# A change to a kernel

A Trainium2 kernel in raw Bass. Each change is traced through the code before it is run; then its result is given, and at the end why.

## The inputs

From the reference program:

~~~python
kernel_name = 'mk_adaln_ffn_d1_seqx_r8_d6c93b'
~~~

The reference program's inputs, by name, type and shape:

~~~text
x: float32 [8, 128, 128]
itok_B_0_8: int32 [8]
L0_cond_W1: float32 [10, 128, 32]
L0_cond_b1: float32 [10, 32]
L0_cond_W2: float32 [10, 32, 128]
L0_cond_b2: float32 [10, 128]
L0_cond_gamma: float32 [10, 128]
L0_cond_beta: float32 [10, 128]
L0_ffn_router_w: float32 [8, 128]
L0_ffn_expert_gate: float32 [8, 128, 256]
L0_ffn_expert_up: float32 [8, 128, 256]
L0_ffn_expert_down: float32 [8, 256, 128]
L0_ffn_shared_gate: float32 [128, 256]
L0_ffn_shared_up: float32 [128, 256]
L0_ffn_shared_down: float32 [256, 128]
~~~

## The kernel

This version passes the check below. Parts that the changes do not touch are left out, as marked.

~~~python
from contextlib import ExitStack
import concourse.bass as bass
from concourse import mybir
from concourse.alu_op_type import AluOpType as ALU
P = 128
F32 = mybir.dt.float32
BF16 = mybir.dt.bfloat16
I32 = mybir.dt.int32
U32 = mybir.dt.uint32
ACT = mybir.ActivationFunctionType
AX_X = mybir.AxisListType.X
LN_EPS = 1e-5
def adaln_moe_kernel(nc, x, ids, w1, b1, w2, b2, gamma, beta, router_w,
                     expert_gate, expert_up, expert_down, shared_gate, shared_up, shared_down, out):
    B, S, H = x.shape
    L, _, A = w1.shape
    E, _, FF = expert_gate.shape
    K2 = FF // P
    T = B * S
    assert S == P and H == P and K2 == 2
    GROUPS = 2
    GB = B // GROUPS
# ... lines 23 to 29 stand in the diff
    slots_x = nc.dram_tensor("slots_x", (TILES * P, ROW), F32, kind="Internal").ap()
    slots_r = nc.dram_tensor("slots_r", (TILES * P, H), F32, kind="Internal").ap()
    out_rows = out.rearrange("b s h -> (b s) h")
    with ExitStack() as ctx:
        def sb(name, shape, dt=F32):
            return ctx.enter_context(nc.sbuf_tensor(name, shape, dt))
        def sem(name):
            return ctx.enter_context(nc.semaphore(name))
        bank = [ctx.enter_context(nc.psum_tensor(f"bank{i}", [P, 512], F32)) for i in range(8)]
        ident = sb("ident", [P, P])
# ... lines 40 to 49 stand in the diff
        x_tok = sb("x_tok", [P, B, H])
        ids_sb = sb("ids_sb", [L, B], I32)
        w1_all = sb("w1_all", [P, L, A])
        w2_all = sb("w2_all", [A + 1, L, H])
        b1_rows = sb("b1_rows", [L, A])
        gamma_rows = sb("gamma_rows", [L, H])
        beta_rows = sb("beta_rows", [L, H])
        rw_rows = sb("rw_rows", [E, H])
        gu_sh = sb("gu_sh", [P, 2, FF])
        down_sh = sb("down_sh", [P, K2, H])
        gu_ex = sb("gu_ex", [P, E, 2 * FF])
        down_ex = sb("down_ex", [P, E, K2, H])
        lang_hot = sb("lang_hot", [L, B])
        params = sb("params", [P, 3 * B + E])
        w1_sel = sb("w1_sel", [P, B, A])
        xT = sb("xT", [P, B, S])
        hT = sb("hT", [A + 1, B, S])
        stats = sb("stats", [P, B, 6])
        mv = sb("mv", [P, B, 2])
        std = sb("std", [P, B])
        eps = sb("eps", [P, 1])
        rstd = sb("rstd", [P, B])
        z = sb("z", [P, B, H])
        nT = sb("nT", [P, B, S])
        top = sb("top", [P, B])
        half_tanh = sb("half_tanh", [P, B])
        score = sb("score", [P, B])
        is_top = sb("is_top", [P, B, E])
        ranked = sb("ranked", [P, B, E])
# ... lines 79 to 85 stand in the diff
        slot_fix = sb("slot_fix", [P, B])
# ... lines 87 to 94 stand in the diff
        x_rows = sb("x_rows", [P, B, ROW])
        sg = sb("sg", [P, 2, 512])
        hs = sb("hs", [P, K2, T])
        r_rows = sb("r_rows", [P, B, H])
        slot_x = sb("slot_x", [P, TILES, ROW])
        slot_r = sb("slot_r", [P, TILES, H])
# ... lines 101 to 103 left out
        ehT = sb("ehT", [P, 2, K2, P])
        y = sb("y", [P, TILES, H])
        x_in = [sem(f"x_in{i}") for i in range(2)]
        ids_in, b1_in, w1_in, w2_in, par_in = sem("ids_in"), sem("b1_in"), sem("w1_in"), sem("w2_in"), sem("par_in")
        sh_in, gu_in, down_in = sem("sh_in"), sem("gu_in"), sem("down_in")
        pool_const, dve_const = sem("pool_const"), sem("dve_const")
        lang_hot_done, params_ps, params_done = sem("lang_hot_done"), sem("params_ps"), sem("params_done")
        w1_even, w1_odd, xT_ps, xT_done = sem("w1_even"), sem("w1_odd"), sem("xT_ps"), sem("xT_done")
        hT_ps, hT_even, hT_odd, v_ps = sem("hT_ps"), sem("hT_even"), sem("hT_odd"), sem("v_ps")
        stats_done, mv_done, std_done, rstd_done = sem("stats_done"), sem("mv_done"), sem("std_done"), sem("rstd_done")
# ... lines 114 to 120 stand in the diff
        fill_x, fill_r, x_out, r_out = sem("fill_x"), sem("fill_r"), sem("x_out"), sem("r_out")
        sg_ps, su_ps, sg_done, hs_done = sem("sg_ps"), sem("su_ps"), sem("sg_done"), sem("hs_done")
        sd_ps, r_done = sem("sd_ps"), sem("r_done")
        PIECES = [(E, E + 1), (E + 1, E + RARE), (0, 3), (3, E), (E + RARE, TILES)]
        slot_x_in = [sem(f"slot_x_in{i}") for i in range(len(PIECES))]
        slot_r_in = [sem(f"slot_r_in{i}") for i in range(len(PIECES))]
        class Run:
            def __init__(self, name, tiles, lag):
# ... lines 129 to 132 left out
                self.exT_ps, self.exT_done = sem(f"{name}_exT_ps"), sem(f"{name}_exT_done")
                self.gu_ps, self.eg_done, self.eh_done = sem(f"{name}_gu_ps"), sem(f"{name}_eg_done"), sem(f"{name}_eh_done")
                self.ehT_ps, self.ehT_done = sem(f"{name}_ehT_ps"), sem(f"{name}_ehT_done")
                self.y_ps, self.y_copied = sem(f"{name}_y_ps"), sem(f"{name}_y_copied")
                self.y_done, self.y_out = sem(f"{name}_y_done"), sem(f"{name}_y_out")
        rare = Run("rare", list(range(E + RARE, TILES)), lag=2)
# ... lines 139 to 149 stand in the diff
            return bk[0:A, at * S:(at + 1) * S]
        def load_numbers(engine, row, n, high):
            values = []
            for i in range(0, n, 4):
                regs = [engine.alloc_register(f"{row.name}_{k}") for k in range(i, min(i + 4, n))]
                engine.reg_load(regs, row[0:1, i:i + len(regs)])
                values += [engine.snap(r, min_val=0, max_val=high) for r in regs]
# ... lines 157 to 159 left out
        def _(sp):
            xr = x.rearrange("b s h -> s b h")
            sp.dma_start(x_tok[:, 0:GB, :], xr[:, 0:GB, :]).then_inc(x_in[0], 16)
            sp.dma_start(ids_sb[:], ids.rearrange("(a b) -> a b", a=1).to_broadcast([L, B])).then_inc(ids_in, 16)
            sp.dma_start(x_tok[:, GB:B, :], xr[:, GB:B, :]).then_inc(x_in[1], 16)
# ... lines 165 to 167 left out
            sp.dma_start(gamma_rows[:], gamma).then_inc(par_in, 16)
            sp.dma_start(beta_rows[:], beta).then_inc(par_in, 16)
            sp.dma_start(rw_rows[:], router_w).then_inc(par_in, 16)
            sp.dma_start(gu_sh[:, 0, :], shared_gate).then_inc(sh_in, 16)
            sp.dma_start(gu_sh[:, 1, :], shared_up).then_inc(sh_in, 16)
            sp.dma_start(down_sh[:], shared_down.rearrange("(k p) h -> p k h", p=P)).then_inc(sh_in, 16)
            sp.wait_ge(dve_const, 3)
            sp.dma_start(slots_x.rearrange("(j p) w -> p j w", p=P),
                         empty_row[:].unsqueeze(1).to_broadcast([P, TILES, ROW])).then_inc(fill_x, 16)
            sp.dma_start(slots_r.rearrange("(j p) h -> p j h", p=P),
                         empty_row[:, 0:H].unsqueeze(1).to_broadcast([P, TILES, H])).then_inc(fill_r, 16)
# ... lines 179 to 190 left out
        def _(pool):
            nc.gpsimd.memset(ident[:], 0.0).then_inc(pool_const, 1)
            pool.wait_ge(pool_const, 1)
            nc.gpsimd.affine_select(out=ident[:], in_=ident[:], compare_op=ALU.not_equal, fill=1.0, base=0,
                                    pattern=[[-1, P]], channel_multiplier=1).then_inc(pool_const, 1)
            nc.gpsimd.iota(lang_no[:], [[0, 1]], base=0, channel_multiplier=1,
                           allow_small_or_imprecise_dtypes=True).then_inc(pool_const, 1)
            pool.wait_ge(ids_in, 16)
            lang = load_numbers(nc.gpsimd, ids_sb, B, L - 1)
            pool.wait_ge(w1_in, 16)
# ... lines 201 to 225 stand in the diff
                    in_=x_rows[:, b, :], in_offset=None).then_inc(x_out, 16)
            pool.wait_ge(fill_r, 16)
            for b in range(B):
                pool.wait_ge(r_done, b + 1)
                nc.gpsimd.indirect_dma_start(
                    out=slots_r, out_offset=bass.IndirectOffsetOnAxis(ap=slot[:, b:b + 1], axis=0),
                    in_=r_rows[:, b, :], in_offset=None).then_inc(r_out, 16)
            def tiles_out(run):
                for i, tile in enumerate(run.tiles):
                    pool.wait_ge(slot_x_in[piece_of(tile)], 16)
                    pool.wait_ge(run.y_done, i + 1)
                    nc.gpsimd.indirect_dma_start(
                        out=out_rows,
                        out_offset=bass.IndirectOffsetOnAxis(ap=slot_x[:, tile, H:H + 1].bitcast(U32), axis=0),
# ... lines 240 to 248 left out
        def _(pe):
            def keep_warm(n, blocks=4):
                for _ in range(n):
                    nc.tensor.matmul(bank[7][:, 0:blocks * P], warm[:], warm[:].unsqueeze(1).to_broadcast([P, blocks, P]),
                                     start=True, stop=True)
            pe.wait_ge(warm_set, 1)
            keep_warm(8)
            pe.wait_ge(pool_const, 2)
            for g in range(GROUPS):
                pe.wait_ge(x_in[g], 16)
                for b in range(g * GB, (g + 1) * GB):
                    last = nc.tensor.transpose(bank[g][:, (b % GB) * S:(b % GB + 1) * S], x_tok[:, b, :], ident[:])
                last.then_inc(xT_ps, 1)
            lang = load_numbers(nc.tensor, ids_sb, B, L - 1)
            for g in range(GROUPS):
                pe.wait_ge(xT_done, g + 1)
                for b in [*range(g * GB, (g + 1) * GB, 2), *range(g * GB + 1, (g + 1) * GB, 2)]:
                    pe.wait_ge(w1_odd if b % 2 else w1_even, b // 2 + 1)
                    last = nc.tensor.matmul(h_place(b), w1_sel[:, b, :], xT[:, b, :], start=True, stop=True)
                    if b % GB >= GB - 2:
                        last.then_inc(hT_ps, 1)
                if g == 0:
                    pe.wait_ge(b1_in, 16)
                    pe.wait_ge(lang_hot_done, 1)
                    nc.tensor.matmul(bank[0][0:A, 2 * B:3 * B], b1_rows[:], lang_hot[:], start=True, stop=True
                                     ).then_inc(params_ps, 1)
            pe.wait_ge(w2_in, 32)
            pe.wait_ge(dve_const, 1)
            for g in range(GROUPS):
                for b in range(g * GB, (g + 1) * GB):
                    nc.tensor.matmul(bank[4 + g][:, (b % GB) * H:(b % GB + 1) * H], xT[:, b, :], ident[:],
                                     start=(b % GB == 0), stop=False, skip_group_check=True)
                for b in range(g * GB, (g + 1) * GB):
                    pe.wait_ge(hT_odd if b % 2 else hT_even, b // 2 + 1)
                    last = nc.tensor.matmul(bank[4 + g][:, (b % GB) * H:(b % GB + 1) * H], hT[:, b, :],
# ... lines 284 to 306 stand in the diff
                if i >= 2:
                    pe.wait_ge(hs_done, i - 1)
                nc.tensor.matmul(bank[SH_BANKS[k][u]][:, 0:(b - a) * S], gu_sh[:, u, k * P:(k + 1) * P],
# ... lines 310 to 367 stand in the diff
                    shared_up(K2 * (s + 1), 0)
                    shared_up(K2 * (s + 1), 1)
                shared_down(s)
                if s + 1 < len(SEGMENTS):
                    shared_up(K2 * (s + 1) + 1, 0)
                    shared_up(K2 * (s + 1) + 1, 1)
            def expert_tiles(run, expert):
                def turn_x(i):
# ... lines 376 to 378 left out
                    nc.tensor.transpose(bank[EX_X[i % 2]][:, 0:P], slot_x[:, run.tiles[i], 0:H], ident[:]
                                        ).then_inc(run.exT_ps, 1)
                def gate_up(i):
# ... lines 382 to 384 left out
                    if i < run.over:
                        last = nc.tensor.matmul(bank[EX_GU[i % 2]][:], exT[:, i % 2, :],
                                                gu_ex[:, bass.ds(expert[i], 1), :], start=True, stop=True)
                    else:
                        for k in range(2 * K2):
                            last = nc.tensor.matmul(bank[EX_GU[i % 2]][:, k * P:(k + 1) * P],
                                                    gu_ex[:, expert[i], k * P:(k + 1) * P], exT[:, i % 2, :],
                                                    start=True, stop=True)
                    last.then_inc(run.gu_ps, 1)
                def turn_h(i):
# ... lines 395 to 397 left out
                    for k in range(K2):
                        last = nc.tensor.transpose(bank[EX_H[i % 2]][:, k * P:(k + 1) * P],
                                                   eh[:, i % 3, k * P:(k + 1) * P], ident[:])
                    last.then_inc(run.ehT_ps, 1)
                def down(i):
# ... lines 403 to 408 left out
                    for k in range(K2):
                        hidden = ehT[:, i % 2, k, :] if i < run.over else eh[:, i % 3, k * P:(k + 1) * P]
                        last = nc.tensor.matmul(bank[EX_Y[i % 2]][:, 0:H], hidden,
                                                down_ex[:, bass.ds(expert[i], 1), k, :],
                                                start=(k == 0), stop=(k == K2 - 1))
                    last.then_inc(run.y_ps, 1)
                turn_x(0)
                for i in range(run.n + 2):
# ... lines 417 to 419 left out
                        down(i - 2)
                    if i < run.n:
                        gate_up(i)
                    if 0 <= i - 2 < run.over:
# ... lines 424 to 430 stand in the diff
            pe.wait_ge(down_in, 16)
            with nc.tensor.If(rare_in_use(nc.tensor)):
                expert_tiles(rare, expert[RARE:])
                pe.wait_ge(rare.y_copied, rare.n)
            keep_warm(8)
            expert_tiles(main, expert[:RARE] + list(range(E)))
        @block.scalar
        def _(act):
            act.dma_start(w1_all[:], w1.rearrange("l h a -> h l a")).then_inc(w1_in, 16)
            act.wait_ge(warm_set, 2)
            nc.scalar.activation(std[:, 0:1], eps[:], ACT.Sqrt)
            for g in range(GROUPS):
                act.wait_ge(xT_ps, g + 1)
                nc.scalar.activation(xT[:, g * GB:(g + 1) * GB, :], bank[g][:], ACT.Copy).then_inc(xT_done, 1)
            act.wait_ge(params_done, 1)
            for g in range(GROUPS):
                act.wait_ge(hT_ps, 2 * g + 1)
# ... lines 448 to 465 stand in the diff
                if i >= 2:
                    act.wait_ge(hs_done, i - 1)
# ... lines 468 to 481 stand in the diff
                    act.wait_ge(run.exT_ps, i + 1)
                    if i >= 2:
                        act.wait_ge(run.gu_ps, i - 1)
                    nc.scalar.activation(exT[:, i % 2, :], bank[EX_X[i % 2]][:, 0:P], ACT.Copy).then_inc(run.exT_done, 1)
                x_evacuate(0)
                for i in range(run.n):
# ... lines 488 to 492 left out
                    nc.scalar.activation(eg[:, i % 2, :], bank[EX_GU[i % 2]][:, 0:FF], ACT.Silu).then_inc(run.eg_done, 1)
# ... lines 494 to 498 left out
        def _(dve):
            nc.vector.memset(warm[:], 0.0).then_inc(warm_set, 1)
            nc.vector.memset(eps[:], LN_EPS).then_inc(warm_set, 1)
# ... lines 502 to 504 left out
            nc.vector.memset(empty_row[:, H:ROW].bitcast(I32), NO_TOKEN).then_inc(dve_const, 1)
            nc.vector.memset(ones[:], 1.0).then_inc(dve_const, 1)
            dve.wait_ge(ids_in, 16)
            dve.wait_ge(pool_const, 3)
            nc.vector.tensor_scalar(lang_hot[:], ids_sb[:], lang_no[0:L, :], None, ALU.is_equal).then_inc(lang_hot_done, 1)
# ... lines 510 to 513 left out
            dve.wait_ge(params_ps, 1)
            nc.vector.tensor_copy(params[0:A, 2 * B:3 * B], bank[0][0:A, 2 * B:3 * B]).then_inc(params_done, 1)
            dve.wait_ge(params_done, 1)
            for g in range(GROUPS):
                dve.wait_ge(hT_ps, 2 * g + 2)
                for b in range(g * GB + 1, (g + 1) * GB, 2):
                    nc.vector.tensor_scalar(hT[0:A, b, :], h_place(b), params[0:A, 2 * B + b:2 * B + b + 1], 0.0,
                                            ALU.add, ALU.max).then_inc(hT_odd, 1)
            def statistics(g):
                dve.wait_ge(v_ps, g + 1)
                for b in range(g * GB, (g + 1) * GB):
                    nc.vector.bn_stats(stats[:, b, :], bank[4 + g][:, (b % GB) * H:(b % GB + 1) * H]
                                       ).then_inc(stats_done, 1)
# ... lines 527 to 552 stand in the diff
                dve.wait_ge(su_ps, i + 1)
                nc.vector.tensor_tensor(hs[:, k, a * S:b * S], sg[:, i % 2, 0:(b - a) * S],
                                        bank[SH_BANKS[k][1]][:, 0:(b - a) * S], ALU.mult).then_inc(hs_done, 1)
# ... lines 556 to 609 stand in the diff
                residual(s)
            def expert_tiles(run):
                def gated(i):
                    dve.wait_ge(run.eg_done, i + 1)
                    if i >= 3:
                        dve.wait_ge(run.ehT_ps if i - 3 < run.over else run.y_ps, i - 2)
                    nc.vector.tensor_tensor(eh[:, i % 3, :], eg[:, i % 2, :], bank[EX_GU[i % 2]][:, FF:2 * FF],
                                            ALU.mult).then_inc(run.eh_done, 1)
                def y_copy(i):
                    dve.wait_ge(run.y_ps, i + 1)
                    nc.vector.tensor_copy(y[:, run.tiles[i], :], bank[EX_Y[i % 2]][:, 0:H]).then_inc(run.y_copied, 1)
                def add_r(i):
# ... lines 622 to 624 left out
                    nc.vector.tensor_tensor(y[:, tile, :], y[:, tile, :], slot_r[:, tile, :], ALU.add
# ... lines 626 to 664 left out
~~~

## The check

Each version is built for the chip and then run in the instruction-level simulator with its race detector on. The run must end, and the outputs must be finite and agree with the reference within bounds. A version can fail by a data race, a semaphore race, a deadlock, NaN or inf, wrong values, a read of memory that it has not written, or a refusal by the build. The simulator fills memory that was never written with NaN and refuses most reads of bytes that still belong to an earlier tile. The race detector takes semaphore waits and drains, with what follows from them, as order. Queue order serves between TensorE's matmuls and transposes, except in the row-tile case below; on another engine it does not order a compute instruction's write after an earlier compute instruction's read, whatever the distance. It also counts as data races, when nothing orders them, two engines on one PSUM bank and 32-partition quadrant, reads included; two matmuls from different row tiles of one tiling mode into one bank and quadrant; and two Pool instructions in which different Q7 cores both read or both write the same 16 partitions, the cores being counted from each operand's start partition. A wait on an engine's compute instruction covers its earlier compute instructions. Most reads of SBUF or PSUM bytes last written under another tensor's name are refused, padding included.

## Change 1, to the kernel above

~~~diff
--- before.py
+++ after.py
@@ -23,7 +23,10 @@
     OVER = (T - P) // P
     TILES = E + OVER
     RARE = 4
-    COUNT = 2 * E
+    FIRST, KEPT, USED = 0, E, 2 * E
+    AGAIN = 2 * E + 1
+    ALL = AGAIN + E
+    COUNT = ALL + 1
     ROW = H + 1
     SEGMENTS = [(0, 4), (4, B)]
     NO_TOKEN = 4 * T
@@ -40,10 +43,12 @@
         tri = sb("tri", [P, P], BF16)
         ones = sb("ones", [P, P], BF16)
         rev = sb("rev", [P, E])
-        before = sb("before", [E, E + 1], BF16)
-        behind = sb("behind", [1, E + 1], BF16)
+        from_first = sb("from_first", [E, ALL], BF16)
+        from_all = sb("from_all", [E, E + 1], BF16)
+        behind = sb("behind", [1, E], BF16)
         thresholds = sb("thresholds", [E, OVER])
         bounds = sb("bounds", [1, OVER, E - 1])
+        steps = sb("steps", [1, OVER])
         warm = sb("warm", [P, P], BF16)
         lang_no = sb("lang_no", [P, 1])
         empty_row = sb("empty_row", [P, ROW])
@@ -79,7 +84,7 @@
         first = sb("first", [P, B])
         hot = sb("hot", [P, B, E], BF16)
         over_k = sb("over_k", [E, OVER])
-        over_n = sb("over_n", [E, 1], BF16)
+        over_n = sb("over_n", [E, GROUPS], BF16)
         base = sb("base", [P, B])
         place_hot = sb("place_hot", [P, B, E])
         place = sb("place", [P, B])
@@ -87,8 +92,17 @@
         shift_hot = sb("shift_hot", [P, B, E])
         shift = sb("shift", [P, B])
         shifted = sb("shifted", [P, B])
+        table = sb("table", [P, AGAIN])
+        pair_hot = sb("pair_hot", [P, GB, 2, E])
+        pair = sb("pair", [P, GB, 2])
+        beyond = sb("beyond", [P, GB])
+        slot_near = sb("slot_near", [P, GB])
         slot = sb("slot", [P, B], U32)
-        past = sb("past", [1, OVER, E - 1])
+        starts = sb("starts", [1, E])
+        starts_kept = sb("starts_kept", [1, E])
+        past = sb("past", [1, OVER, 2, E - 1])
+        past_sum = sb("past_sum", [1, OVER])
+        own = sb("own", [1, OVER])
         over_ex_f = sb("over_ex_f", [1, OVER])
         over_size = sb("over_size", [1, 1], I32)
         over_ex = sb("over_ex", [1, OVER], I32)
@@ -114,7 +128,8 @@
         z_done, zT_ps = sem("z_done"), sem("zT_ps")
         nT_act, nT_dve = sem("nT_act"), sem("nT_dve")
         logits_ps, top_done, tanh_done, score_done = sem("logits_ps"), sem("top_done"), sem("tanh_done"), sem("score_done")
-        route, hot_done, pos_ps, pos_read = sem("route"), sem("hot_done"), sem("pos_ps"), sem("pos_read")
+        route = [sem(f"route{g}") for g in range(GROUPS)]
+        hot_done, pos_ps, pos_read, table_done = sem("hot_done"), sem("pos_ps"), sem("pos_read"), sem("table_done")
         count_ps, over_n_done, shift_ps, warm_set = sem("count_ps"), sem("over_n_done"), sem("shift_ps"), sem("warm_set")
         slot_done, over_ex_done = sem("slot_done"), sem("over_ex_done")
         n_ps, scaled = sem("n_ps"), sem("scaled")
@@ -139,11 +154,12 @@
         main = Run("main", list(range(E, E + RARE)) + list(range(E)), lag=4)
         def rare_in_use(engine):
             engine.wait_ge(over_ex_done, 2)
-            return engine.value_load(over_size[0:1, 0:1], min_val=-P, max_val=P * (OVER - 1)) > P * (RARE - 1)
+            return engine.value_load(over_size[0:1, 0:1], min_val=0, max_val=P * OVER) > P * RARE
         def piece_of(j):
             return next(i for i, (a, b) in enumerate(PIECES) if a <= j < b)
         EX_X, EX_GU, EX_H, EX_Y = (2, 5), (0, 1), (4, 7), (3, 6)
-        SH_BANKS = [(4, 7), (0, 1)]
+        NUM = (2, 5)
+        SH_BANKS = [(0, 7), (1, 2)]
         def h_place(b):
             bk = bank[(2, 3, 6, 7)[2 * (b // GB) + b % 2]]
             at = (b % GB) // 2
@@ -201,25 +217,42 @@
             for b in range(0, B, 2):
                 nc.gpsimd.tensor_copy(w1_sel[:, b:b + 1, :], w1_all[:, bass.ds(lang[b], 1), :]).then_inc(w1_even, 1)
             nc.gpsimd.memset(tri[:], 1.0).then_inc(pool_const, 1)
-            nc.gpsimd.memset(before[:], float(P)).then_inc(pool_const, 1)
-            pool.wait_ge(pool_const, 5)
+            nc.gpsimd.memset(from_first[:, FIRST:E], float(P)).then_inc(pool_const, 1)
+            nc.gpsimd.memset(from_first[:, KEPT:KEPT + E], 0.0).then_inc(pool_const, 1)
+            nc.gpsimd.memset(from_first[:, USED:USED + 1], float(P)).then_inc(pool_const, 1)
+            nc.gpsimd.memset(from_first[:, AGAIN:ALL], -float(P)).then_inc(pool_const, 1)
+            nc.gpsimd.memset(from_all[:], float(P)).then_inc(pool_const, 1)
+            pool.wait_ge(pool_const, 9)
             nc.gpsimd.affine_select(out=tri[:], in_=tri[:], compare_op=ALU.is_gt, fill=0.0, base=0,
                                     pattern=[[1, P]], channel_multiplier=-1).then_inc(pool_const, 1)
-            nc.gpsimd.affine_select(out=before[:], in_=before[:], compare_op=ALU.is_gt, fill=0.0, base=0,
+            nc.gpsimd.affine_select(out=from_first[:, FIRST:E], in_=from_first[:, FIRST:E], compare_op=ALU.is_gt,
+                                    fill=0.0, base=0, pattern=[[1, E]], channel_multiplier=-1).then_inc(pool_const, 1)
+            nc.gpsimd.affine_select(out=from_first[:, KEPT:KEPT + E], in_=from_first[:, KEPT:KEPT + E],
+                                    compare_op=ALU.not_equal, fill=float(P), base=0, pattern=[[1, E]],
+                                    channel_multiplier=-1).then_inc(pool_const, 1)
+            nc.gpsimd.affine_select(out=from_first[:, AGAIN:ALL], in_=from_first[:, AGAIN:ALL], compare_op=ALU.is_gt,
+                                    fill=float(P), base=0, pattern=[[1, E]], channel_multiplier=-1).then_inc(pool_const, 1)
+            pool.wait_ge(pool_const, 13)
+            nc.gpsimd.affine_select(out=from_first[:, AGAIN:ALL], in_=from_first[:, AGAIN:ALL],
+                                    compare_op=ALU.not_equal, fill=0.0, base=0, pattern=[[1, E]],
+                                    channel_multiplier=-1).then_inc(pool_const, 1)
+            nc.gpsimd.affine_select(out=from_all[:], in_=from_all[:], compare_op=ALU.is_gt, fill=0.0, base=0,
                                     pattern=[[1, E + 1]], channel_multiplier=-1).then_inc(pool_const, 1)
             nc.gpsimd.iota(rev[:], [[-1, E]], base=E, channel_multiplier=0,
                            allow_small_or_imprecise_dtypes=True).then_inc(pool_const, 1)
-            nc.gpsimd.iota(behind[:], [[-P, E + 1]], base=P * (E - 1), channel_multiplier=0,
+            nc.gpsimd.iota(behind[:], [[-P, E]], base=P * (E - 1), channel_multiplier=0,
                            allow_small_or_imprecise_dtypes=True).then_inc(pool_const, 1)
             nc.gpsimd.iota(thresholds[:], [[P, OVER]], base=P, channel_multiplier=0,
                            allow_small_or_imprecise_dtypes=True).then_inc(pool_const, 1)
             nc.gpsimd.iota(bounds[:], [[P, OVER], [-P, E - 1]], base=P * (E - 2), channel_multiplier=0,
                            allow_small_or_imprecise_dtypes=True).then_inc(pool_const, 1)
+            nc.gpsimd.iota(steps[:], [[P, OVER]], base=0, channel_multiplier=0,
+                           allow_small_or_imprecise_dtypes=True).then_inc(pool_const, 1)
             nc.gpsimd.iota(x_rows[:, :, H].bitcast(I32), [[P, B]], base=0, channel_multiplier=1).then_inc(pool_const, 1)
-            pool.wait_ge(pool_const, 12)
+            pool.wait_ge(pool_const, 21)
             pool.wait_ge(fill_x, 16)
-            pool.wait_ge(slot_done, 1)
             for b in range(B):
+                pool.wait_ge(slot_done, b // GB + 1)
                 pool.wait_ge(scaled, b + 1)
                 nc.gpsimd.indirect_dma_start(
                     out=slots_x, out_offset=bass.IndirectOffsetOnAxis(ap=slot[:, b:b + 1], axis=0),
@@ -284,23 +317,25 @@
                                             w2_all[:, bass.ds(lang[b], 1), :], start=False, stop=(b % GB == GB - 1),
                                             skip_group_check=True)
                 last.then_inc(v_ps, 1)
-            pe.wait_ge(par_in, 48)
+                if g == 0:
+                    pe.wait_ge(par_in, 48)
+                    pe.wait_ge(xT_done, 2)
+                    nc.tensor.matmul(bank[1][:, 0:B], gamma_rows[:], lang_hot[:], start=True, stop=True)
+                    nc.tensor.matmul(bank[1][:, B:2 * B], beta_rows[:], lang_hot[:], start=True, stop=True)
+                    nc.tensor.transpose(bank[1][:, 3 * B:3 * B + E], rw_rows[:], ident[0:E, 0:E]).then_inc(params_ps, 1)
+            keep_warm(1)
             pe.wait_ge(params_done, 1)
-            nc.tensor.matmul(bank[1][:, 0:B], gamma_rows[:], lang_hot[:], start=True, stop=True)
-            nc.tensor.matmul(bank[1][:, B:2 * B], beta_rows[:], lang_hot[:], start=True, stop=True)
-            nc.tensor.transpose(bank[1][:, 3 * B:3 * B + E], rw_rows[:], ident[0:E, 0:E]).then_inc(params_ps, 1)
-            keep_warm(8)
             def turn_z(b, at):
                 pe.wait_ge(z_done, b + 1)
                 return nc.tensor.transpose(at, z[:, b, :], ident[:])
-            def router(g):
-                for b in range(g * GB, (g + 1) * GB):
+            def router(first, end):
+                for b in range(first, end):
                     if b in (4, 5):
                         pe.wait_ge(nT_dve, b - 3)
                     else:
                         pe.wait_ge(nT_act, b + 1 if b < 4 else b - 1)
-                    last = nc.tensor.matmul(bank[2][:, b * E:(b + 1) * E], nT[:, b, :], params[:, 3 * B:3 * B + E],
-                                            start=True, stop=True)
+                    last = nc.tensor.matmul(bank[NUM[b // GB]][:, (b % GB) * E:(b % GB + 1) * E], nT[:, b, :],
+                                            params[:, 3 * B:3 * B + E], start=True, stop=True)
                 return last
             def shared_up(i, u):
                 (a, b), k = SEGMENTS[i // K2], i % K2
@@ -310,58 +345,70 @@
                                  nT[:, a:b, :], start=True, stop=True).then_inc(su_ps if u else sg_ps, 1)
             def shared_down(s):
                 pe.wait_ge(hs_done, K2 * (s + 1))
-                pe.wait_ge(scaled, GB)
-                pe.wait_ge(pos_read, 1)
+                pe.wait_ge(scaled, B)
                 for b in range(*SEGMENTS[s]):
                     if b >= 2:
                         pe.wait_ge(r_done, b - 1)
                     for k in range(K2):
-                        last = nc.tensor.matmul(bank[(3, 2)[b % 2]][:, 0:H], hs[:, k, b * S:(b + 1) * S],
+                        last = nc.tensor.matmul(bank[(3, 6)[b % 2]][:, 0:H], hs[:, k, b * S:(b + 1) * S],
                                                 down_sh[:, k, :], start=(k == 0), stop=(k == K2 - 1))
                     last.then_inc(sd_ps, 1)
+            def turn_n(g):
+                for b in range(g * GB, (g + 1) * GB):
+                    last = nc.tensor.transpose(bank[3 + 3 * g][:, (b % GB) * H:(b % GB + 1) * H], nT[:, b, :], ident[:])
+                last.then_inc(n_ps, 1)
+            def count(g):
+                pe.wait_ge(hot_done, g + 1)
+                for b in range(g * GB, (g + 1) * GB):
+                    last = nc.tensor.matmul(bank[4][0:E, COUNT:COUNT + 1], hot[:, b, :], ones[:, 0:1],
+                                            start=(b == 0), stop=False, skip_group_check=True)
+                last.then_inc(count_ps, 1)
+            def places(g):
+                at = bank[NUM[g]]
+                nc.tensor.matmul(at[:, 0:GB * E], tri[:], hot[:, g * GB:(g + 1) * GB, :], start=True, stop=False,
+                                 skip_group_check=True)
+                for b in range((g + 1) * GB - 1):
+                    after = max(b + 1, g * GB) - g * GB
+                    last = nc.tensor.matmul(at[:, after * E:GB * E], ones[:],
+                                            hot[:, b:b + 1, :].to_broadcast([P, GB - after, E]),
+                                            start=False, stop=(b == (g + 1) * GB - 2), skip_group_check=True)
+                last.then_inc(pos_ps, 1)
             for b in range(GB):
                 keep_warm(1, 2)
                 last = turn_z(b, bank[0][:, b * S:(b + 1) * S])
             last.then_inc(zT_ps, 1)
+            keep_warm(3)
+            router(0, GB).then_inc(logits_ps, 1)
+            turn_n(0)
             pe.wait_ge(params_done, 2)
             for b in (4, 5):
-                keep_warm(1, 2)
                 last = turn_z(b, bank[1][:, (b - 4) * S:(b - 3) * S])
             last.then_inc(zT_ps, 1)
+            pe.wait_ge(sh_in, 48)
+            shared_up(0, 0)
             for b in (6, 7):
-                keep_warm(1, 2)
                 last = turn_z(b, bank[6][:, (b - 6) * S:(b - 5) * S])
             last.then_inc(zT_ps, 1)
-            keep_warm(1)
-            router(0)
-            keep_warm(1)
-            router(1).then_inc(logits_ps, 1)
-            def turn_n(g):
-                for b in range(g * GB, (g + 1) * GB):
-                    last = nc.tensor.transpose(bank[3 + 3 * g][:, (b % GB) * H:(b % GB + 1) * H], nT[:, b, :], ident[:])
-                last.then_inc(n_ps, 1)
-            turn_n(0)
-            pe.wait_ge(sh_in, 48)
-            shared_up(0, 0)
-            pe.wait_ge(pool_const, 12)
+            pe.wait_ge(pool_const, 21)
             pe.wait_ge(dve_const, 4)
-            pe.wait_ge(hot_done, 1)
-            for b in range(B):
-                last = nc.tensor.matmul(bank[5][0:E, COUNT:COUNT + 1], hot[:, b, :], ones[:, 0:1], start=(b == 0), stop=(b == B - 1))
-            last.then_inc(count_ps, 1)
-            nc.tensor.matmul(bank[2][:, 0:B * E], tri[:], hot[:], start=True, stop=False, skip_group_check=True)
-            for b in range(B - 1):
-                last = nc.tensor.matmul(bank[2][:, (b + 1) * E:B * E], ones[:],
-                                        hot[:, b:b + 1, :].to_broadcast([P, B - 1 - b, E]),
-                                        start=False, stop=(b == B - 2), skip_group_check=True)
-            last.then_inc(pos_ps, 1)
+            count(0)
+            places(0)
+            router(4, 6)
+            pe.wait_ge(over_n_done, 1)
+            nc.tensor.matmul(bank[4][:, FIRST:FIRST + E], ones[0:1, :], behind[:], start=False, stop=False,
+                             skip_group_check=True)
+            nc.tensor.matmul(bank[4][:, 0:ALL], over_n[:, 0:1].to_broadcast([E, P]), from_first[:], start=False, stop=False,
+                             skip_group_check=True).then_inc(shift_ps, 1)
+            router(6, B).then_inc(logits_ps, 1)
+            shared_up(0, 1)
             turn_n(1)
-            pe.wait_ge(over_n_done, 1)
-            nc.tensor.matmul(bank[5][:, 0:E + 1], ones[0:1, :], behind[:], start=True, stop=False)
-            nc.tensor.matmul(bank[5][:, 0:E + 1], over_n[:].to_broadcast([E, P]), before[:],
-                             start=False, stop=True).then_inc(shift_ps, 1)
-            shared_up(0, 1)
+            pe.wait_ge(table_done, 1)
+            count(1)
+            places(1)
             shared_up(1, 0)
+            pe.wait_ge(over_n_done, 2)
+            nc.tensor.matmul(bank[4][:, AGAIN:ALL + 1], over_n[:, 1:2].to_broadcast([E, P]), from_all[:], start=False,
+                             stop=True, skip_group_check=True).then_inc(shift_ps, 1)
             shared_up(1, 1)
             for s in range(len(SEGMENTS)):
                 if s + 1 < len(SEGMENTS):
@@ -424,7 +471,7 @@
                         down(i - 2)
                     if 1 <= i <= run.over:
                         turn_h(i - 1)
-            pe.wait_ge(over_ex_done, 1)
+            pe.wait_ge(over_ex_done, 2)
             expert = load_numbers(nc.tensor, over_ex, OVER, E - 1)
             pe.wait_ge(r_done, B)
             pe.wait_ge(gu_in, 32)
@@ -448,18 +495,19 @@
                 for b in range(g * GB, (g + 1) * GB, 2):
                     nc.scalar.activation(hT[0:A, b, :], h_place(b), ACT.Relu,
                                          bias=params[0:A, 2 * B + b:2 * B + b + 1]).then_inc(hT_even, 1)
-            for g in range(GROUPS):
+            def deviation(g):
                 act.wait_ge(mv_done, (g + 1) * GB)
                 nc.scalar.activation(std[:, g * GB:(g + 1) * GB], mv[:, g * GB:(g + 1) * GB, 1], ACT.Sqrt, bias=eps[:]
                                      ).then_inc(std_done, 1)
-            act.wait_ge(std_done, GROUPS)
-            nc.scalar.activation(half_tanh[:, 0:1], eps[:], ACT.Silu)
-            act.wait_ge(params_done, 2)
-            for b in (0, 1, 2, 3, 6, 7):
+            def affine(b):
                 act.wait_ge(zT_ps, 1 if b < GB else 3)
                 at = bank[0][:, b * S:(b + 1) * S] if b < GB else bank[6][:, (b - 6) * S:(b - 5) * S]
                 nc.scalar.activation(nT[:, b, :], at, ACT.Identity,
                                      scale=params[:, b:b + 1], bias=params[:, B + b:B + b + 1]).then_inc(nT_act, 1)
+            def half_tanhs(g):
+                act.wait_ge(top_done, g + 1)
+                nc.scalar.activation(half_tanh[:, g * GB:(g + 1) * GB], top[:, g * GB:(g + 1) * GB], ACT.Tanh, scale=0.5
+                                     ).then_inc(tanh_done, 1)
             def gate_silu(i):
                 n = (SEGMENTS[i // K2][1] - SEGMENTS[i // K2][0]) * S
                 act.wait_ge(sg_ps, i + 1)
@@ -468,14 +516,26 @@
                 nc.scalar.activation(sg[:, i % 2, 0:n], bank[SH_BANKS[i % K2][0]][:, 0:n], ACT.Silu).then_inc(sg_done, 1)
             def scale_rows(b):
                 act.wait_ge(n_ps, b // GB + 1)
+                act.wait_ge(score_done, b // GB + 1)
                 nc.scalar.activation(x_rows[:, b, 0:H], bank[3 + 3 * (b // GB)][:, (b % GB) * H:(b % GB + 1) * H],
                                      ACT.Copy, scale=score[:, b:b + 1]).then_inc(scaled, 1)
-            act.wait_ge(top_done, 1)
-            nc.scalar.activation(half_tanh[:], top[:], ACT.Tanh, scale=0.5).then_inc(tanh_done, 1)
-            act.wait_ge(score_done, 1)
-            for b in range(B):
+            deviation(0)
+            act.wait_ge(params_done, 2)
+            for b in range(GB):
+                affine(b)
+            deviation(1)
+            act.wait_ge(std_done, GROUPS)
+            nc.scalar.activation(half_tanh[:, B - 1:B], eps[:], ACT.Silu)
+            half_tanhs(0)
+            for b in (6, 7):
+                affine(b)
+            for b in range(GB):
                 scale_rows(b)
-            for i in range(K2 * len(SEGMENTS)):
+            gate_silu(0)
+            half_tanhs(1)
+            for b in range(GB, B):
+                scale_rows(b)
+            for i in range(1, K2 * len(SEGMENTS)):
                 gate_silu(i)
             def expert_tiles(run):
                 def x_evacuate(i):
@@ -527,26 +587,27 @@
                 for b in range(g * GB, (g + 1) * GB):
                     dve.wait_ge(stats_done, b + 1)
                     nc.vector.bn_aggr(mv[:, b, :], stats[:, b, :]).then_inc(mv_done, 1)
-            def normalize(g):
+            def deviation(g):
                 dve.wait_ge(std_done, g + 1)
                 nc.vector.reciprocal(rstd[:, g * GB:(g + 1) * GB], std[:, g * GB:(g + 1) * GB]).then_inc(rstd_done, 1)
-                dve.wait_ge(rstd_done, g + 1)
-                for b in range(g * GB, (g + 1) * GB):
-                    nc.vector.tensor_scalar(z[:, b, :], bank[4 + g][:, (b % GB) * H:(b % GB + 1) * H],
-                                            mv[:, b, 0:1], rstd[:, b:b + 1], ALU.subtract, ALU.mult).then_inc(z_done, 1)
+            def normalize(b):
+                dve.wait_ge(rstd_done, b // GB + 1)
+                nc.vector.tensor_scalar(z[:, b, :], bank[4 + b // GB][:, (b % GB) * H:(b % GB + 1) * H],
+                                        mv[:, b, 0:1], rstd[:, b:b + 1], ALU.subtract, ALU.mult).then_inc(z_done, 1)
+            def affine(b):
+                dve.wait_ge(zT_ps, 2)
+                nc.vector.tensor_scalar(nT[:, b, :], bank[1][:, (b - 4) * S:(b - 3) * S],
+                                        params[:, b:b + 1], params[:, B + b:B + b + 1], ALU.mult, ALU.add
+                                        ).then_inc(nT_dve, 1)
             statistics(0)
-            statistics(1)
-            normalize(0)
             dve.wait_ge(params_ps, 2)
             nc.vector.tensor_copy(params[:, 0:2 * B], bank[1][:, 0:2 * B])
             nc.vector.tensor_copy(params[:, 3 * B:3 * B + E], bank[1][:, 3 * B:3 * B + E]).then_inc(params_done, 1)
-            normalize(1)
-            dve.wait_ge(params_done, 2)
-            dve.wait_ge(zT_ps, 2)
-            for b in (4, 5):
-                nc.vector.tensor_scalar(nT[:, b, :], bank[1][:, (b - 4) * S:(b - 3) * S],
-                                        params[:, b:b + 1], params[:, B + b:B + b + 1], ALU.mult, ALU.add
-                                        ).then_inc(nT_dve, 1)
+            deviation(0)
+            for b in range(GB):
+                normalize(b)
+            statistics(1)
+            deviation(1)
             def shared_hidden(i):
                 (a, b), k = SEGMENTS[i // K2], i % K2
                 dve.wait_ge(sg_done, i + 1)
@@ -556,54 +617,140 @@
             def residual(s):
                 for b in range(*SEGMENTS[s]):
                     dve.wait_ge(sd_ps, b + 1)
-                    nc.vector.tensor_tensor(r_rows[:, b, :], bank[(3, 2)[b % 2]][:, 0:H], x_tok[:, b, :], ALU.add
+                    nc.vector.tensor_tensor(r_rows[:, b, :], bank[(3, 6)[b % 2]][:, 0:H], x_tok[:, b, :], ALU.add
                                             ).then_inc(r_done, 1)
-            dve.wait_ge(logits_ps, 1)
-            dve.wait_ge(pool_const, 12)
-            logits = bank[2][:, 0:B * E].rearrange("p (b e) -> p b e", b=B)
-            nc.vector.tensor_reduce(top[:], logits, AX_X, ALU.max).then_inc(top_done, 1)
-            dve.wait_ge(top_done, 1)
-            nc.vector.tensor_tensor(is_top[:], logits, top[:].unsqueeze(2).to_broadcast([P, B, E]),
-                                    ALU.is_equal).then_inc(route, 1)
-            dve.wait_ge(route, 1)
-            nc.vector.tensor_tensor(ranked[:], is_top[:], rev[:].unsqueeze(1).to_broadcast([P, B, E]),
-                                    ALU.mult).then_inc(route, 1)
-            dve.wait_ge(tanh_done, 1)
-            nc.vector.tensor_scalar(score[:], half_tanh[:], 0.5, 0.5, ALU.mult, ALU.add).then_inc(score_done, 1)
-            dve.wait_ge(route, 2)
-            nc.vector.tensor_reduce(first[:], ranked[:], AX_X, ALU.max).then_inc(route, 1)
-            dve.wait_ge(route, 3)
-            nc.vector.tensor_tensor(hot[:], ranked[:], first[:].unsqueeze(2).to_broadcast([P, B, E]),
-                                    ALU.is_equal).then_inc(hot_done, 1)
-            nc.vector.tensor_scalar(base[:], first[:], -float(P), float(P * E), ALU.mult, ALU.add).then_inc(route, 1)
-            dve.wait_ge(count_ps, 1)
-            nc.vector.tensor_scalar(over_k[:], thresholds[:], bank[5][0:E, COUNT:COUNT + 1], None, ALU.is_lt, ALU.add,
-                                    accum_out=over_n[:]).then_inc(over_n_done, 1)
-            dve.wait_ge(pos_ps, 1)
-            dve.wait_ge(hot_done, 1)
-            before_me = bank[2][:, 0:B * E].rearrange("p (b e) -> p b e", b=B)
-            nc.vector.tensor_tensor(place_hot[:], before_me, hot[:], ALU.mult).then_inc(pos_read, 1)
-            dve.wait_ge(pos_read, 1)
-            nc.vector.tensor_reduce(place[:], place_hot[:], AX_X, ALU.add).then_inc(route, 1)
-            dve.wait_ge(route, 5)
-            nc.vector.tensor_tensor(slot_fix[:], place[:], base[:], ALU.add).then_inc(route, 1)
-            dve.wait_ge(shift_ps, 1)
-            nc.vector.tensor_tensor(shift_hot[:], hot[:], bank[5][:, 0:E].unsqueeze(1).to_broadcast([P, B, E]),
-                                    ALU.mult).then_inc(route, 1)
-            dve.wait_ge(route, 7)
-            nc.vector.tensor_reduce(shift[:], shift_hot[:], AX_X, ALU.add).then_inc(route, 1)
-            dve.wait_ge(route, 8)
-            nc.vector.scalar_tensor_tensor(out=shifted[:], in0=place[:], scalar=float(P), in1=shift[:],
-                                           op0=ALU.is_ge, op1=ALU.mult).then_inc(route, 1)
-            dve.wait_ge(route, 9)
-            nc.vector.tensor_tensor(slot[:], slot_fix[:], shifted[:], ALU.add).then_inc(slot_done, 1)
-            nc.vector.tensor_tensor(past[:], bank[5][0:1, 1:E].unsqueeze(1).to_broadcast([1, OVER, E - 1]), bounds[:],
-                                    ALU.is_le).then_inc(route, 1)
-            dve.wait_ge(route, 10)
-            nc.vector.tensor_reduce(over_ex_f[:], past[:], AX_X, ALU.add).then_inc(route, 1)
-            dve.wait_ge(route, 11)
+            def of(g, t):
+                return t[:, g * GB:(g + 1) * GB]
+            def numbers(g):
+                return bank[NUM[g]][:, 0:GB * E].rearrange("p (b e) -> p b e", b=GB)
+            def find_top(g):
+                dve.wait_ge(logits_ps, g + 1)
+                nc.vector.tensor_reduce(of(g, top), numbers(g), AX_X, ALU.max).then_inc(top_done, 1)
+            def find_is_top(g):
+                dve.wait_ge(top_done, g + 1)
+                nc.vector.tensor_tensor(of(g, is_top), numbers(g), of(g, top).unsqueeze(2).to_broadcast([P, GB, E]),
+                                        ALU.is_equal).then_inc(route[g], 1)
+            def find_ranked(g):
+                dve.wait_ge(route[g], 1)
+                nc.vector.tensor_tensor(of(g, ranked), of(g, is_top), rev[:].unsqueeze(1).to_broadcast([P, GB, E]),
+                                        ALU.mult).then_inc(route[g], 1)
+            def find_first(g):
+                dve.wait_ge(route[g], 2)
+                nc.vector.tensor_reduce(of(g, first), of(g, ranked), AX_X, ALU.max).then_inc(route[g], 1)
+            def find_hot(g):
+                dve.wait_ge(route[g], 3)
+                nc.vector.tensor_tensor(of(g, hot), of(g, ranked), of(g, first).unsqueeze(2).to_broadcast([P, GB, E]),
+                                        ALU.is_equal).then_inc(hot_done, 1)
+            def find_base(g):
+                nc.vector.tensor_scalar(of(g, base), of(g, first), -float(P), float(P * E), ALU.mult, ALU.add
+                                        ).then_inc(route[g], 1)
+            def find_score(g):
+                dve.wait_ge(tanh_done, g + 1)
+                nc.vector.tensor_scalar(of(g, score), of(g, half_tanh), 0.5, 0.5, ALU.mult, ALU.add
+                                        ).then_inc(score_done, 1)
+            def find_over_n(g):
+                dve.wait_ge(count_ps, g + 1)
+                if g:
+                    dve.wait_ge(over_n_done, g)
+                nc.vector.tensor_scalar(over_k[:], thresholds[:], bank[4][0:E, COUNT:COUNT + 1], None, ALU.is_lt,
+                                        ALU.add, accum_out=over_n[:, g:g + 1]).then_inc(over_n_done, 1)
+            def find_place_hot(g):
+                dve.wait_ge(pos_ps, g + 1)
+                dve.wait_ge(hot_done, g + 1)
+                nc.vector.tensor_tensor(of(g, place_hot), numbers(g), of(g, hot), ALU.mult).then_inc(pos_read, 1)
+            def find_place(g):
+                dve.wait_ge(pos_read, g + 1)
+                nc.vector.tensor_reduce(of(g, place), of(g, place_hot), AX_X, ALU.add).then_inc(route[g], 1)
+            def find_slot_fix(g):
+                dve.wait_ge(route[g], 5)
+                nc.vector.tensor_tensor(of(g, slot_fix), of(g, place), of(g, base), ALU.add).then_inc(route[g], 1)
+            def find_shift_hot(g):
+                dve.wait_ge(shift_ps, g + 1)
+                at = AGAIN if g else FIRST
+                nc.vector.tensor_tensor(of(g, shift_hot), of(g, hot),
+                                        bank[4][:, at:at + E].unsqueeze(1).to_broadcast([P, GB, E]),
+                                        ALU.mult).then_inc(route[g], 1)
+            def find_shift(g, step):
+                dve.wait_ge(route[g], step)
+                nc.vector.tensor_reduce(of(g, shift), of(g, shift_hot), AX_X, ALU.add).then_inc(route[g], 1)
+            def find_shifted(g, step, what):
+                dve.wait_ge(route[g], step)
+                nc.vector.scalar_tensor_tensor(out=of(g, shifted), in0=what, scalar=float(P), in1=of(g, shift),
+                                               op0=ALU.is_ge, op1=ALU.mult).then_inc(route[g], 1)
+            def find_slot(g, step, near):
+                dve.wait_ge(route[g], step)
+                nc.vector.tensor_tensor(of(g, slot), near, of(g, shifted), ALU.add).then_inc(slot_done, 1)
+            dve.wait_ge(pool_const, 21)
+            normalize(4)
+            normalize(5)
+            find_top(0)
+            normalize(6)
+            find_is_top(0)
+            normalize(7)
+            find_ranked(0)
+            find_first(0)
+            affine(4)
+            find_hot(0)
+            find_score(0)
+            find_base(0)
+            affine(5)
+            find_over_n(0)
+            find_place_hot(0)
+            find_place(0)
+            find_slot_fix(0)
+            find_shift_hot(0)
+            nc.vector.tensor_copy(table[:], bank[4][:, 0:AGAIN]).then_inc(table_done, 1)
+            find_shift(0, 7)
+            find_shifted(0, 8, of(0, place))
+            find_top(1)
+            find_slot(0, 9, of(0, slot_fix))
+            find_is_top(1)
+            find_ranked(1)
+            find_first(1)
+            find_hot(1)
+            find_base(1)
+            dve.wait_ge(hot_done, 2)
+            dve.wait_ge(table_done, 1)
+            nc.vector.tensor_tensor(pair_hot[:], of(1, hot).unsqueeze(2).to_broadcast([P, GB, 2, E]),
+                                    table[:, FIRST:2 * E].rearrange("p (k e) -> p k e", k=2).unsqueeze(1)
+                                    .to_broadcast([P, GB, 2, E]), ALU.mult).then_inc(route[1], 1)
+            find_over_n(1)
+            find_place_hot(1)
+            dve.wait_ge(route[1], 5)
+            nc.vector.tensor_reduce(pair[:], pair_hot[:], AX_X, ALU.add).then_inc(route[1], 1)
+            dve.wait_ge(pos_read, 2)
+            nc.vector.tensor_reduce(of(1, place), of(1, place_hot), AX_X, ALU.add).then_inc(route[1], 1)
+            find_score(1)
+            dve.wait_ge(route[1], 7)
+            nc.vector.tensor_tensor(of(1, slot_fix), of(1, place), of(1, base), ALU.add).then_inc(route[1], 1)
+            nc.vector.scalar_tensor_tensor(out=of(1, shifted), in0=of(1, place), scalar=float(P), in1=pair[:, :, 0],
+                                           op0=ALU.is_ge, op1=ALU.mult).then_inc(route[1], 1)
+            find_shift_hot(1)
+            nc.vector.tensor_tensor(beyond[:], of(1, place), pair[:, :, 1], ALU.subtract).then_inc(route[1], 1)
+            dve.wait_ge(route[1], 9)
+            nc.vector.tensor_tensor(slot_near[:], of(1, slot_fix), of(1, shifted), ALU.add).then_inc(route[1], 1)
+            find_shift(1, 10)
+            find_shifted(1, 13, beyond[:])
+            find_slot(1, 14, slot_near[:])
+            nc.vector.tensor_tensor(starts_kept[:], table[0:1, FIRST:E], table[0:1, KEPT:KEPT + E], ALU.add
+                                    ).then_inc(route[1], 1)
+            nc.vector.tensor_tensor(past[:, :, 0, :], table[0:1, 1:E].unsqueeze(1).to_broadcast([1, OVER, E - 1]),
+                                    bounds[:], ALU.is_le).then_inc(route[1], 1)
+            nc.vector.tensor_scalar(own[:], steps[:], table[0:1, USED:USED + 1], float(E - 1), ALU.is_ge, ALU.mult
+                                    ).then_inc(route[1], 1)
+            dve.wait_ge(route[1], 17)
+            nc.vector.tensor_tensor(starts[:], starts_kept[:], bank[4][0:1, AGAIN:ALL], ALU.add).then_inc(route[1], 1)
+            dve.wait_ge(route[1], 18)
+            nc.vector.tensor_tensor(past[:, :, 1, :], starts[:, 1:E].unsqueeze(1).to_broadcast([1, OVER, E - 1]),
+                                    bounds[:], ALU.is_le).then_inc(route[1], 1)
+            dve.wait_ge(route[1], 19)
+            nc.vector.tensor_reduce(past_sum[:], past[:].rearrange("p j k e -> p j (k e)"), AX_X, ALU.add
+                                    ).then_inc(route[1], 1)
+            dve.wait_ge(route[1], 20)
+            nc.vector.tensor_tensor(over_ex_f[:], past_sum[:], own[:], ALU.subtract).then_inc(route[1], 1)
+            nc.vector.tensor_copy(over_size[:], bank[4][0:1, ALL:ALL + 1]).then_inc(over_ex_done, 1)
+            dve.wait_ge(route[1], 21)
             nc.vector.tensor_copy(over_ex[:], over_ex_f[:]).then_inc(over_ex_done, 1)
-            nc.vector.tensor_copy(over_size[:], bank[5][0:1, E:E + 1]).then_inc(over_ex_done, 1)
             for s in range(len(SEGMENTS)):
                 for k in range(K2):
                     shared_hidden(s * K2 + k)
~~~

### Trace

1. The hunks in order.
 - Constants: FIRST, KEPT, USED = 0, E, 2E; AGAIN = 2E+1; ALL = 3E+1; COUNT = 3E+2.
 - New buffers: `from_first`, `from_all`, `steps`, `table`, `pair_hot`, `pair`, `beyond`, `slot_near`, `starts`, `starts_kept`, `past_sum`, `own`; `behind` narrows to E, `over_n` gets GROUPS columns.
 - Semaphores: `route` becomes two, `table_done` is new.
 - Banks: router numbers go to banks 2 and 5, SH_BANKS to (0,7),(1,2), the table and counts to bank 4, shared_down to banks 3 and 6.
 - Pool: more constants, `pool_const` to 21; scatters wait `slot_done` per group.
 - PE: params matmuls move into g == 0; routing is split by group.
 - ACT and DVE: the work is reordered per group.

2. `pool_const`. Three increments come first, tri makes 4, five memsets make 9, which matches the wait. Four selects make 13. Two more selects, then rev, behind, thresholds, bounds, steps and x_rows, make 21. The second select on AGAIN:ALL follows the wait for 13. The count closes.

3. `route[1]`. is_top 1, ranked 2, first 3, base 4, pair_hot 5, pair 6, place 7, slot_fix 8, shifted 9, shift_hot 10, beyond 11, slot_near 12, shift 13, second shifted 14, starts_kept 15, past 16, own 17, starts 18, past 19, sum 20, over_ex_f 21. The second write of `shifted` waits for 13, so its reader slot_near (12) is finished. `route[0]` runs to 9 and find_slot(0) waits for 9. All increments are on DVE.

4. Could the new order deadlock? find_top(0) needs logits_ps 1, hence nT_act 4, hence z_done 4 and params_done 2, both issued earlier on DVE. affine(4) needs zT_ps 2, hence z_done 6, also earlier. count(0) needs hot_done 1, and find_over_n(0) comes after both affines. PE then needs over_n_done 1, and router(6,8) needs nT_act 6, which ACT gives after half_tanhs(0). half_tanhs(1) on ACT needs top_done 2, which does not need gate 1. No cycle appears.

5. Bank reuse.
 - Bank 5: the v of group 1 is last read by normalize(7); turn_z(7) waits z_done 8 before router(4,6).
 - Bank 2: h of group 0 is evacuated before router(0,4); shared_up(1,1) follows table_done, issued after find_place_hot(0) on DVE.
 - Bank 1: xT_done 2 precedes the params matmuls, params_done 2 precedes turn_z(4), and nT_dve 2 precedes shared_up(1,0).
 - Banks 3 and 6: `pe.wait_ge(scaled, B)` covers the ACT reads before shared_down.
 - Bank 4: normalize(3) is covered by z_done 4. count(1) waits table_done, which covers the DVE reads. The expert run waits over_ex_done 2.
 No bank conflict is found.

6. Which written bits does bank 4 hold when the table is built? The v group of g == 0 runs four `xT @ ident` matmuls on all 128 partitions with H = 128 columns each, so all 512 columns of bank 4 have data and set bits in four quadrants. Later keep_warm goes to bank 7, turn_z to banks 0, 1 and 6, the router to 2 and 5, turn_n(0) to 3. None touches bank 4.

7. Next comes count(0): `nc.tensor.matmul(bank[4][0:E, COUNT:COUNT + 1], hot[:, b, :], ones[:, 0:1], start=(b == 0), ...)`. The stationary operand has E columns, so the output is E partitions from 0. By the Trainium skill's PSUM page, a first matmul clears the bits of the whole bank only in the 32-partition quadrants that it writes. `gu_ex` takes 2 KiB per expert and partition and `down_ex` 1 KiB, so three of these KiB per expert keep E well under 97 and the last quadrant cannot be reached. For any E up to 32 only partitions 0-31 are cleared.

8. The table matmuls follow: `nc.tensor.matmul(bank[4][:, FIRST:FIRST + E], ones[0:1, :], behind[:], start=False, ...)` and `bank[4][:, 0:ALL]` with `over_n[:, 0:1]`, also start=False. In quadrant 0 the bits of columns 0 to 3E are clear, so behind overwrites and over_n adds or overwrites as meant. In quadrants 1 to 3 the bits are still set from step 6, so both add onto v. Partition 40, column FIRST+e, ends as v[40, e] + P*(E-1-e) + P*(sum). Does a start elsewhere close this? places(0) starts in bank 2 only. A memset of bank 4 is not printed, and the last read of v does not clear data. The removed code had `start=True` on the behind matmul over [:, 0:E+1], which did clear all quadrants; that is gone.

9. Consequence. DVE reads all 128 partitions: find_shift_hot(0), `table`, and find_shift_hot(1) at AGAIN. `table[0:1, ...]`, `over_size` and `starts` use partition 0 and are right. Tokens on partitions 32-127 whose `place` is at least 128 get a shift with v noise of a few units, different per partition. `beyond` is also off, so a token near the edge can take or miss the AGAIN shift. T tokens go to E experts of P rows, and the kernel is built for overflow tiles, so such tokens are expected.

10. What does the noise do to the output? Two overflow tokens of one expert with neighbouring places get offsets that differ by units, so their `slot` values can coincide and one row of slots_x is lost. Its token number then appears in no tile, and tiles_out never writes its row of `out`. Other tokens land in another expert's tile and give finite wrong values. A never-written row holds NaN in a memory filled with NaN, if that fill covers the output tensor.

11. Remaining items. `half_tanh[:, B - 1:B]` as the dummy target is not read by find_score(0). `over_k` is rewritten after over_n_done 1. `behind` and the from tables are multiples of 128 and exact in bf16. SBUF growth is small. These close.

12. Forecast. The sure fault is the stale v added in quadrants 1 to 3 of bank 4, on every schedule, with no ordering fault before it. It corrupts slots, so some output rows are never written and others are wrong. Unwritten rows would be met as NaN; were the output prefilled with finite data, the same fault would show as wrong values.

Verdict before the run: it produces NaN or inf (chance of passing: 17 in 100).

### Result

The version failed with a data race.

~~~text
RaceCondition: Single-core race (core 0)
WRITE(slots_x) without proper synchronization with prior op WRITE(slots_x) that updates x_out to 32, but this WRITE only waited on x_out >= 0. Both are SDMA packets (numbered per (queue, engine) ring, over the whole run, in the order their producers registered them): prior is packet #1 on SWDGE queue 0 (qPoolDynamic) engine 13; current is packet #2 on SWDGE queue 0 (qPoolDynamic) engine 10: different SDMA engines of one queue, and nothing but a waited semaphore orders packets across engines. Remedy: wait the earlier DMA's semaphore before issuing the later one, or keep every packet of one dest [cut]
Prior Instruction I-173 :  PL DMACopy out=[dt.float32@slots_x_set:[[129, 1920], [1, 129]]] in=[dt.float32@x_rows_set+129:[[1032, 128], [1, 129]], dt.uint32@slot_set+1:[[8, 128], [1, 1]], R[Pool_last_index_171]] queue=qPoolDynamic mode=Copy oob_is_err=True cce_op=AluOpType.bypass single_packet=False ant_dge_precooked=False  update:S[x_out]+=16
Current Instruction I-178 :  PL DMACopy out=[dt.float32@slots_x_set:[[129, 1920], [1, 129]]] in=[dt.float32@x_rows_set+258:[[1032, 128], [1, 129]], dt.uint32@slot_set+2:[[8, 128], [1, 1]], R[Pool_last_index_176]] queue=qPoolDynamic mode=Copy oob_is_err=True cce_op=AluOpType.bypass single_packet=False ant_dge_precooked=False  update:S[x_out]+=16
~~~

## Trying a fix

Steps 7 to 10 found it: stale v in bank 4's quadrants 1 to 3 makes `slot` values coincide. The scatters I-173 and I-178, reading `slot_set+1` and `slot_set+2`, then write one slots_x row from engines 13 and 10. All four quadrants need initialising before `count(0)`.

~~~diff
--- before.py
+++ after.py
@@ -362,5 +362,5 @@
                 for b in range(g * GB, (g + 1) * GB):
                     last = nc.tensor.matmul(bank[4][0:E, COUNT:COUNT + 1], hot[:, b, :], ones[:, 0:1],
-                                            start=(b == 0), stop=False, skip_group_check=True)
+                                            start=False, stop=False, skip_group_check=True)
                 last.then_inc(count_ps, 1)
             def places(g):
@@ -392,4 +392,6 @@
             pe.wait_ge(pool_const, 21)
             pe.wait_ge(dve_const, 4)
+            nc.tensor.matmul(bank[4][:, 0:COUNT + 1], warm[:], warm[:, 0:COUNT + 1], start=True, stop=False,
+                             skip_group_check=True)
             count(0)
             places(0)
~~~

The zero matmul spans 128 partitions, so counts and table terms accumulate onto zeros everywhere; a later start for the shift would instead have lost the count's bit. z_done 4 already orders it after the v reads. 1920 slot rows and eight slot columns give E = 8, so COUNT + 1 = 27 fits `warm`. No semaphore count changes, and the two-stage slot and tile arithmetic closes. A second fault hidden later in the expert run remains the main risk. Chance of passing: 88 in 100.

The patched version passed the check.

The pass bears out stale sums in bank 4 as what made the slots coincide; the patched version was not run on a chip. The zero matmul cures the fault, adds no wait and gives up no part of the change. "All four quadrants need initialising" goes too far: the failing `count(0)` already cleared quadrant 0. With the zero matmul first, its old `start=(b == 0)` would likely serve too; neither hunk ran alone.

## Why change 1 failed

The deciding rule is the Trainium skill's PSUM page: `first_mm` clears the written bits of the bank only in the quadrants that the matmul writes, and a matmul without it adds wherever a bit is still set. Before the change the `behind` matmul in bank 5 had `start=True` over 128 partitions, which protected the shift sums.

A chip would be harmed: the page reports this bit behaviour as measured on trn2, and the DMA page orders writes on different SDMA engines only by a waited semaphore.

The trace in hindsight. Steps 6 to 9 reach the cause. Step 10 reaches the collision, "their `slot` values can coincide and one row of slots_x is lost", but treats it only as lost data and not as an ordering question.

The printed loop waits on `slot_done` and `scaled`, and no wait on `x_out` stands between one scatter and the next. Only distinct slots keep the eight scatters apart. Once slots coincide, two DMAs write one row with nothing between them, which the check calls a data race, and this comes before any output row is written.

Step 12's "with no ordering fault before it" holds of the stale addition itself, but the step overlooks the ordering fault that follows from it, so its ranking of NaN first is false. Unwritten `out` rows remain a plausible later effect, not run. Step 9's noise "of a few units" was assumed; no printed line bounds v. The counts 9, 13 and 21 of `pool_const` and 21 of `route[1]` are right. The patched version no longer has the stale addition, so the lost rows that step 10 derived from it go too.

To carry over. When a change leaves the only fresh `start=True` of a shared PSUM bank on a matmul with fewer output partitions than the matmuls that follow, check which quadrants still hold set bits. If the wrong values can make the indices of scatters that no semaphore orders coincide, a data race can be reported before NaN or wrong values.
